# A change to a kernel

A Trainium2 kernel in raw Bass for eight cores. Each change is traced through the code before it is run; then its result is given, and at the end why.

## The inputs

From the reference program:

~~~python
kernel_name = 'mk_recurrent_d1_jaxref_1024_8783a4'
~~~

The reference program's inputs, by name, type and shape, before any split over the cores:

~~~text
L0_attn_x: float32 [8, 4096, 1024]
L0_attn_decay_logit: float32 [1024]
L0_attn_W: float32 [1024, 1024]
L0_attn_b: float32 [1024]
L0_attn_conv_w: float32 [1024, 1, 5]
L0_attn_conv_b: float32 [1024]
L0_ffn_cn_w1: float32 [1024, 1024]
L0_ffn_cn_b1: float32 [1024]
L0_ffn_cn_w2: float32 [1024, 512]
L0_ffn_cn_b2: float32 [512]
L0_ffn_cn_w3: float32 [512, 256]
L0_ffn_cn_b3: float32 [256]
L0_ffn_cn_w4: float32 [256, 1]
L0_ffn_cn_b4: float32 [1]
L0_ffn_gc_w1: float32 [1024, 512]
L0_ffn_gc_b1: float32 [512]
L0_ffn_gc_w2: float32 [512, 256]
L0_ffn_gc_b2: float32 [256]
L0_ffn_gc_w3: float32 [256, 1]
L0_ffn_gc_b3: float32 [1]
L0_ffn_adaptive_range: float32 [1]
~~~

## The kernel

This version passes the check below. Parts that the changes do not touch are left out, as marked.

~~~python
import numpy as np
from contextlib import ExitStack
import concourse.bass as bass
import concourse.mybir as mybir
from concourse.bass_utils import run_bass_kernel_spmd
F32 = mybir.dt.float32
BF16 = mybir.dt.bfloat16
AF = mybir.ActivationFunctionType
ALU = mybir.AluOpType
AX = mybir.AxisListType
P = 128
D = 1024
NCH = D // P
T = 4096
TT = 256
NT = T // TT
NB = T // P
EPS = 1e-5
N_CORES = 8
GROUPS = [(0,), (1,), (2, 3), (4, 5), (6, 7), (8, 9), (10, 11), (12, 13), (14,), (15,)]
def group_of(i):
    return [i in g for g in GROUPS].index(True)
SV_DL = 0
SV_BATT = 8
SV_CONVB = 16
# ... lines 26 to 30 left out
SV_CW = 44
SV_W4 = 84
SV_G3 = 86
SV = 88
def build_nc():
    nc = bass.Bass("TRN2", target_bir_lowering=False)
    xt = nc.dram_tensor("x_t", [NT, P, NCH * TT], F32, kind="ExternalInput").ap()
    xr_h = nc.dram_tensor("x_n", [NT, P, 2 * D], F32, kind="ExternalInput").ap()
    wts_h = nc.dram_tensor("w_ret_t", [4, P, 2 * D], F32, kind="ExternalInput").ap()
    w1_h = nc.dram_tensor("cn_w1", [P, NCH, D], F32, kind="ExternalInput").ap()
    w2_h = nc.dram_tensor("cn_w2", [P, NCH, 512], F32, kind="ExternalInput").ap()
    w3_h = nc.dram_tensor("cn_w3", [P, 4, 256], F32, kind="ExternalInput").ap()
    g1_h = nc.dram_tensor("gc_w1", [P, NCH, 512], F32, kind="ExternalInput").ap()
    g2_h = nc.dram_tensor("gc_w2", [P, 4, 256], F32, kind="ExternalInput").ap()
    sv_h = nc.dram_tensor("svec", [P, SV], F32, kind="ExternalInput").ap()
    sr_h = nc.dram_tensor("srow", [1, 4], F32, kind="ExternalInput").ap()
    yt = nc.dram_tensor("y_t", [NT, P, NCH * TT], F32, kind="ExternalOutput").ap()
    scr = nc.dram_tensor("scr_stats", [NB * 2 * P], F32, kind="Internal").ap()
    uses = [0] * 8
    slot = {}
    held = [None] * 8
    def place(key, bank):
        slot[key] = (bank, uses[bank], held[bank])
        uses[bank] += 1
        held[bank] = key
    held[6] = ("z", 0)
    place(("mr", 0), 4)
    place(("mr", 1), 5)
    for j in range(4):
        place(("u", 0, j), (2 * j) % 6)
        place(("v", 0, j), (2 * j + 1) % 6)
    place(("l2", 0, 0, 0), 2)
    place(("l2", 0, 0, 1), 3)
    place(("l3", 0, 0), 4)
    place(("l4", 0, 0), 5)
    for d in range(4):
        place(("a", 0, d), d)
    place("gz", 4)
    place("g1", 5)
    place("g2", 6)
    place("g3", 7)
    for k in range(NT):
        if k > 0:
            place(("a", k, 1), 1)
            place(("a", k, 2), 5)
            place(("a", k, 3), 6)
        place(("l2", k, 1, 0), 2)
        place(("l2", k, 1, 1), 3)
        place(("l3", k, 1), 4)
        place(("l4", k, 1), 7)
        if k + 1 < NT:
            for j in range(4):
                place(("u", k + 1, j), 2 * j)
                place(("v", k + 1, j), 2 * j + 1)
        if k + 1 < NT:
            place(("l2", k + 1, 0, 0), 0)
            place(("l2", k + 1, 0, 1), 2)
        place(("l2", k, 2, 0), 1)
        place(("l2", k, 2, 1), 3)
        if k + 1 < NT:
            place(("l3", k + 1, 0), 4)
        place(("l3", k, 2), 5)
        if k + 1 < NT:
            place(("l4", k + 1, 0), 6)
            place(("a", k + 1, 0), 0)
        place(("l4", k, 2), 7)
    with ExitStack() as ctx:
        e_ = ctx.enter_context
        def sb(name, shape, dt):
            return e_(nc.sbuf_tensor(name, shape, dt))
        def sem(name):
            return e_(nc.semaphore(name))
        wtsb = sb("wtsb", [P, NCH, D], BF16)
        w1b = sb("w1b", [P, NCH, D], BF16)
        wy = sb("wy", [P, 4, D], BF16)
# ... lines 106 to 122 left out
        ones_f = sb("ones_f", [P, P], F32)
# ... lines 124 to 133 left out
        MR = sb("MR", [P, 512], F32)
        xn = [sb(f"xn{i}", [P, NCH * TT], F32) for i in range(3)]
# ... lines 136 to 138 left out
        Us = sb("Us", [P, NCH, TT], F32)
        Vs = sb("Vs", [P, NCH, TT], F32)
# ... lines 141 to 143 left out
        pre = sb("pre", [P, 4, 2, TT], F32)
        tk = [sb(f"tk{i}", [P, TT], F32) for i in range(3)]
        kt = [sb(f"kt{i}", [P, TT], F32) for i in range(2)]
        al2 = sb("al2", [P, TT], F32)
        be2 = sb("be2", [P, TT], F32)
        al3, be3 = kt
        sv_ = [sb(f"sret{i}", [P, NCH * TT], F32) for i in range(2)]
        Zb = sb("Zb", [P, NCH * TT], F32)
        Ss = sb("Ss", [P, NCH * TT], F32)
        xsum = sb("xsum", [P, 4, TT], BF16)
        xr = [sb(f"xr{i}", [P, NCH * TT], F32) for i in range(2)]
        pb = [e_(nc.psum_tensor(f"pb{i}", [P, 512], F32)) for i in range(8)]
        gw1b = sv_[1][:].bitcast(BF16).rearrange("p (c m) -> p c m", c=NCH)
        ring = [xr[0], xr[1], Zb, Ss, xn[2]]
        z_sb = scanb[:, 0, :]
        spread = scanb[:].rearrange("p c t -> p (c t)")
        ident = Us[:, 0, 0:P]
        def ct(t):
            return t[:].rearrange("p (c t) -> p c t", c=NCH)
        def bl(t):
            return t[:].rearrange("p (b f) -> p b f", b=2)
        def by_tile(t):
            return t[:].rearrange("p (t b) -> p t b", b=2)
        def shared(k):
            return pre[:].rearrange("p a b t -> p (a b) t") if k == 0 else ct(Ss)
        s_small = sem("s_small")
        s_w1 = sem("s_w1")
        s_w2 = sem("s_w2")
        s_w3 = sem("s_w3")
        s_g1 = sem("s_g1")
        s_g2 = sem("s_g2")
        s_wst = [sem(f"s_wst{i}") for i in range(2)]
        s_rl = [sem(f"s_rl{i}") for i in range(5)]
# ... lines 177 to 184 left out
        s_full = [sem(f"s_full{i}") for i in range(8)]
# ... lines 186 to 189 left out
        s_wy = sem("s_wy")
# ... lines 191 to 203 left out
        s_xn = sem("s_xn")
# ... lines 205 to 207 left out
        s_car = sem("s_car")
        s_sv = sem("s_sv")
        s_xs = sem("s_xs")
        s_sh = sem("s_sh")
        s_snap = sem("s_snap")
        s_ku = sem("s_ku")
        s_uv = sem("s_uv")
        s_h1 = [sem(f"s_h1_{i}") for i in range(3)]
        s_h2 = [sem(f"s_h2_{i}") for i in range(3)]
        s_h3 = [sem(f"s_h3_{i}") for i in range(3)]
        s_tk = [sem(f"s_tk{i}") for i in range(3)]
        s_kd = sem("s_kd")
        s_pm = sem("s_pm")
        s_pre = sem("s_pre")
        s_ev = sem("s_ev")
# ... lines 223 to 228 left out
        def emptied(key):
# ... lines 230 to 233 left out
            kind, k = key[0], key[1]
            if kind == "z":
                return s_gd, 1
            if kind == "mr":
                return s_xn, k + 1
            if kind == "u":
                return s_ku, 4 * k + key[2] + 1
            if kind == "v":
                return s_uv, 4 * k + key[2] + 1
            if kind == "l2":
                return s_h2[key[2]], 4 * k + 2 * key[3] + 2
            if kind == "l3":
                return s_h3[key[2]], 2 * k + 2
            if kind == "l4":
                return s_tk[key[2]], k + 1
            return s_ev, 4 * k + key[2] + 1
        @block.sync
        def _(sync):
            sync.dma_start(out=svec[:], in_=sv_h).then_inc(s_small, 16)
            sync.dma_start(out=srb[:], in_=sr_h.broadcast_to([P, 4])).then_inc(s_small, 16)
            def ring_load(i):
                if i >= 5:
                    sync.wait_ge(s_z, i - 4)
                sync.dma_start(out=ring[i % 5][:], in_=xr_h[i]).then_inc(s_rl[i % 5], 16)
            def x_load(k):
                sync.dma_start(out=xn[k % 3][:], in_=xt[k]).then_inc(s_x[k % 3], 16)
            def w_load(i):
                if i >= 2:
                    sync.wait_ge(s_wc, i - 1)
                sync.dma_start(out=sv_[i % 2][:], in_=wts_h[i]).then_inc(s_wst[i % 2], 16)
            def mr_load(k):
                if k >= 3:
                    sync.wait_ge(s_xn, k)
                sync.wait_ge(s_scr, 128)
                sync.dma_start(
                    out=MR[:], in_=scr[k * 512:(k + 1) * 512].partition_broadcast(P)).then_inc(s_mr, 16)
            def mean_spread(k):
                sync.wait_ge(s_mr, 16 * (k - 1))
                sync.dma_start(out=ct(xn[k % 3]), in_=MR[:, 0:TT].unsqueeze(1).broadcast_to([P, NCH, TT])
                               ).then_inc(s_nm[k % 3], 16)
# ... lines 274 to 290 left out
            for h in range(2):
                sync.wait_ge(s_mrT, h + 1)
                dst = scr[h * 4096:(h + 1) * 4096].rearrange("(j i q) -> i j q", i=4, q=32)
                for i in range(4):
                    sync.dma_start(out=dst[i], in_=mrT[h][32 * i:32 * i + 32, :]).then_inc(s_scr, 16)
            mr_load(2)
            for k in range(NT):
                if k + 2 < NT:
                    if k == 0:
                        sync.wait_ge(s_z, 15)
                    else:
                        sync.wait_ge(s_out3, k)
                    mean_spread(k + 2)
                if k + 3 < NT:
                    mr_load(k + 3)
                if k == NT - 1:
                    sync.wait_ge(s_out3, NT - 2)
                    sync.dma_start(out=xn[(NT - 3) % 3][:], in_=xt[NT - 1]).then_inc(s_xl, 16)
                if k >= 1:
                    sync.wait_ge(s_xa[(k - 1) % 2], 16 * ((k - 1) // 2 + 1))
                    sync.dma_start(out=yt[k - 1], in_=xr[(k - 1) % 2][:]).then_inc(s_out[(k - 1) % 2], 16)
            for h in range(2):
                sync.wait_ge(s_fin, NT + h)
                sync.dma_start(
                    out=yt[NT - 1].rearrange("p (g h f) -> p g h f", g=2, h=2)[:, :, h, :],
                    in_=xr[(NT - 1) % 2][:].rearrange("p (g h f) -> p g h f", g=2, h=2)[:, :, h, :]
                ).then_inc(s_out[(NT - 1) % 2], 16)
            sync.wait_ge(s_out[0], 16 * (NT // 2))
            sync.wait_ge(s_out[1], 16 * (NT // 2 + 1))
        @block.gpsimd
        def _(pool):
            pool.dma_start(out=w1b[:], in_=w1_h).then_inc(s_w1, 16)
            pool.memset(ident, 1.0).then_inc(s_id, 1)
            pool.wait_ge(s_id, 1)
# ... lines 325 to 334 left out
            def halo(k):
                if k + 1 < NT:
                    pool.wait_ge(s_xn, k + 2)
                    pool.tensor_copy(out=xnb[k % 2][:, :, TT + 2:TT + 4], in_=ct(xn[(k + 1) % 3])[:, :, 0:2])
                    if k >= 1:
                        pool.wait_ge(s_ev, 4 * k)
                    pool.tensor_copy(out=xnb[(k + 1) % 2][:, :, 0:2],
                                     in_=ct(xn[k % 3])[:, :, TT - 2:TT]).then_inc(s_halo, 1)
                else:
                    pool.wait_ge(s_ev, 4 * (k - 1))
                    pool.memset(xnb[k % 2][:, :, TT + 2:TT + 4], 0.0).then_inc(s_halo, 1)
            def add_x(k):
                pool.wait_ge(s_nm[k % 3], 16 * ((k - 2) // 3 + 1))
                pool.dma_start(out=xn[k % 3][:], in_=xt[k], accum_op=ALU.add).then_inc(s_xc[k % 3], 16)
            def add_residual(k):
                pool.wait_ge(s_fin, k + 1)
                pool.dma_start(out=xr[k % 2][:], in_=xt[k], accum_op=ALU.add).then_inc(s_xa[k % 2], 16)
            pool.memset(xnb[0][:, :, 0:2], 0.0)
            pool.wait_ge(s_r, 2)
# ... lines 354 to 368 left out
        def _(act):
            act.wait_ge(s_small, 32)
            act.activation(out=a_t[:], in_=svec[:, SV_DL:SV_DL + 8], func=AF.Tanh, scale=0.5).then_inc(s_at, 1)
            def filled(key):
                b, before, _ = slot[key]
                act.wait_ge(s_full[b], before + 1)
                return pb[b]
            def root(g):
                a, b = 2 * GROUPS[g][0], 2 * GROUPS[g][-1] + 2
                act.wait_ge(s_ve, g + 1)
                act.activation(out=sd[:, a:b], in_=sd[:, a:b], func=AF.Sqrt).then_inc(s_sq, 1)
            def cast_x(k):
                act.wait_ge(s_xn, k + 1)
                act.activation(out=xnb[k % 2][:, :, 2:TT + 2], in_=ct(xn[k % 3]), func=AF.Copy).then_inc(s_cast, 1)
            def cast_scan(k):
                act.wait_ge(s_scan, k + 1)
                act.activation(out=svb[:], in_=scanb[:], func=AF.Copy).then_inc(s_sv, 1)
            def gelu_u(k, j):
                bank = filled(("u", k, j))
                for m in (0, 1):
                    act.activation(out=h1[1][:, 2 * j + m, :], in_=bank[:, m * TT:(m + 1) * TT], func=AF.Gelu,
                                   bias=svec[:, SV_B1 + 2 * j + m:SV_B1 + 2 * j + m + 1]).then_inc(s_h1[0], 1)
            def snap(k, j):
                act.wait_ge(s_sh, 4 * k + j + 1)
                if k >= 2:
                    act.wait_ge(s_uv, 4 * (k - 1) + j + 1)
                bank = pb[slot[("u", k, j)][0]]
                act.activation(out=shared(k)[:, 2 * j:2 * j + 2, :], in_=bank[:].rearrange("p (c t) -> p c t", c=2),
                               func=AF.Copy).then_inc(s_snap, 1)
            def keep_u(k, j):
                bank = filled(("u", k, j))
                if k >= 1:
                    act.wait_ge(s_pm, 8 * (k - 1) + 4 + j + 1)
                act.activation(out=Us[:, 2 * j:2 * j + 2, :], in_=bank[:].rearrange("p (c t) -> p c t", c=2),
                               func=AF.Copy).then_inc(s_ku, 1)
            def gelu_pre(k, c, j):
                n = 8 * k + 4 * (c - 1) + j
                act.wait_ge(s_pre, n + 1)
                for m in (0, 1):
                    act.activation(out=h1[0][:, 2 * j + m, :], in_=pre[:, n % 4, m, :], func=AF.Gelu,
                                   bias=svec[:, SV_B1 + 2 * j + m:SV_B1 + 2 * j + m + 1]).then_inc(s_h1[c], 1)
            def gelu2(k, c, d):
                bank = filled(("l2", k, c, d))
                for m in (0, 1):
                    e = 2 * d + m
                    act.activation(out=h2[c == 0][:, e, :], in_=bank[:, m * TT:(m + 1) * TT], func=AF.Gelu,
                                   bias=svec[:, SV_B2 + e:SV_B2 + e + 1]).then_inc(s_h2[c], 1)
            def gelu3(k, c):
                bank = filled(("l3", k, c))
                for m in (0, 1):
                    act.activation(out=h3[c == 0][:, m, :], in_=bank[:, m * TT:(m + 1) * TT], func=AF.Gelu,
                                   bias=svec[:, SV_B3 + m:SV_B3 + m + 1]).then_inc(s_h3[c], 1)
            def tanh_k(k, c):
                bank = filled(("l4", k, c))
                act.activation(out=tk[c][:], in_=bank[:, 0:TT], func=AF.Tanh, scale=0.5,
                               bias=half_b[:, 0:1]).then_inc(s_tk[c], 1)
            def evict(k, d):
                bank = filled(("a", k, d))
                if d == 0 and k >= 2:
                    act.wait_ge(s_fin, k - 1)
                for m in (0, 1):
                    e = 2 * d + m
                    a = act.activation(out=ct(sv_[k % 2])[:, e, :], in_=bank[:, m * TT:(m + 1) * TT],
                                       func=AF.Identity, bias=bsum[:, e:e + 1])
                a.then_inc(s_ev, 1)
            def tanh_out(k):
                act.wait_ge(s_out3, k + 1)
                act.activation(out=Zb[:], in_=Zb[:], func=AF.Silu).then_inc(s_tg, 1)
            act.wait_ge(s_set, 1)
            root(0)
# ... lines 439 to 529 left out
        def _(dve):
# ... lines 531 to 544 left out
            def settle(inst):
                inst.then_inc(s_kd, 1)
                n_kd[0] += 1
                dve.wait_ge(s_kd, n_kd[0])
            def stats(g):
                for i in GROUPS[g]:
                    dve.wait_ge(s_rl[i % 5], 16 * (i // 5 + 1))
                    for b in range(2):
                        for h in range(2):
                            n = dve.bn_stats(out=bnst[:, 2 * (i % 2) + b, h, :],
                                             in_=bl(ring[i % 5])[:, b, h * 512:(h + 1) * 512])
                n.then_inc(s_bn, 1)
                dve.wait_ge(s_bn, g + 1)
                for i in GROUPS[g]:
                    for b in range(2):
                        n = dve.bn_aggr(out=stat[:, i, :, b], in_=bnst[:, 2 * (i % 2) + b, :, :])
                n.then_inc(s_ag, 1)
                dve.wait_ge(s_ag, g + 1)
                a, b = GROUPS[g][0], GROUPS[g][-1] + 1
                dve.tensor_scalar(out=by_tile(sd)[:, a:b, :], in0=stat[:, a:b, 1, :], scalar1=float(EPS),
                                  scalar2=None, op0=ALU.add).then_inc(s_ve, 1)
            def inverse(g):
                a, b = GROUPS[g][0], GROUPS[g][-1] + 1
                dve.wait_ge(s_sq, g + 1)
                dve.reciprocal(out=stat[:, a:b, 1, :], in_=by_tile(sd)[:, a:b, :]).then_inc(s_r, 1)
            def turn(h):
                dve.wait_ge(s_r, group_of(8 * h + 7) + 1)
                settle(dve.tensor_scalar(out=stat[:, 8 * h:8 * h + 8, 0, :], in0=stat[:, 8 * h:8 * h + 8, 0, :],
                                         scalar1=-1.0, scalar2=None, op0=ALU.mult))
                dve.transpose(out=mrT[h][:],
                              in_=stat[:, 8 * h:8 * h + 8, :, :].rearrange("p t s b -> p (t s b)")).then_inc(s_mrT, 1)
            def spread_out(k):
                dve.wait_ge(s_id, 2)
                if k == 0:
                    dve.tensor_copy(out=sel[:], in_=ident[:, 0:P:32])
                dve.wait_ge(s_r, group_of(k) + 1)
                for b in range(2):
                    for s in range(2):
                        n = 4 * k + 2 * b + s
                        i = dve.tensor_scalar(out=spread[:, n * P:(n + 1) * P], in0=ident,
                                              scalar1=stat[:, k, s, b:b + 1], scalar2=None, op0=ALU.mult)
                i.then_inc(s_spread, 1)
            def normalise(k):
                if k < 2:
                    x4 = xn[k % 3][:].rearrange("p (c b q) -> p c b q", c=NCH, b=2)
                    dve.wait_ge(s_full[4 + k], slot[("mr", k)][1] + 1)
                    mr4 = pb[4 + k][:].rearrange("p (b s q) -> p b s q", b=2, s=2)
                    dve.wait_ge(s_x[k % 3], 16)
                    dve.tensor_sub(out=x4, in0=x4,
                                   in1=mr4[:, :, 0, :].unsqueeze(1).broadcast_to([P, NCH, 2, P])).then_inc(s_ln1, 1)
                    dve.wait_ge(s_ln1, k + 1)
                    dve.tensor_mul(out=x4, in0=x4,
                                   in1=mr4[:, :, 1, :].unsqueeze(1).broadcast_to([P, NCH, 2, P])).then_inc(s_xn, 1)
                else:
                    dve.wait_ge(s_xc[k % 3], 16 * ((k - 2) // 3 + 1))
                    dve.tensor_mul(out=ct(xn[k % 3]), in0=ct(xn[k % 3]),
                                   in1=MR[:, TT:2 * TT].unsqueeze(1).broadcast_to([P, NCH, TT])).then_inc(s_xn, 1)
            def pair_sum(k):
                dve.wait_ge(s_cast, k + 1)
                if k >= 1:
                    dve.wait_ge(s_sh, 4 * k)
                x = xnb[k % 2]
                dve.tensor_add(out=xsum[:], in0=x[:, 0:4, 2:TT + 2], in1=x[:, 4:8, 2:TT + 2]).then_inc(s_xs, 1)
            def v_part(k, j):
                b, before, _ = slot[("v", k, j)]
                if k >= 1:
                    dve.wait_ge(s_pre, 8 * (k - 1) + 4 + j + 1)
                dve.wait_ge(s_snap, 4 * k + j + 1)
                dve.wait_ge(s_full[b], before + 1)
                dve.tensor_sub(out=Vs[:, 2 * j:2 * j + 2, :], in0=shared(k)[:, 2 * j:2 * j + 2, :],
                               in1=pb[b][:].rearrange("p (c t) -> p c t", c=2)).then_inc(s_uv, 1)
            def scan(k):
                dve.wait_ge(s_xn, max(k + 1, 2))
                if k >= 1:
                    dve.wait_ge(s_sv, k)
                    dve.wait_ge(s_car, k)
                for c in range(NCH):
                    s = dve.tensor_tensor_scan(
                        out=scanb[:, c, :], data0=a_s[:, c:c + 1].broadcast_to([P, TT]),
                        data1=ct(xn[k % 3])[:, c, :], initial=carry[:, c:c + 1], op0=ALU.mult, op1=ALU.add)
                s.then_inc(s_scan, 1)
                dve.wait_ge(s_scan, k + 1)
                dve.tensor_copy(out=carry[:], in_=scanb[:, :, TT - 1]).then_inc(s_car, 1)
            def scale_w(i):
                dve.wait_ge(s_wst[i % 2], 16 * (i // 2 + 1))
                for b in range(2):
                    c = 2 * i + b
                    w = dve.tensor_scalar(out=wtsb[:, c, :], in0=bl(sv_[i % 2])[:, b, :],
                                          scalar1=oma[:, c:c + 1], scalar2=None, op0=ALU.mult)
                w.then_inc(s_wc, 1)
            def pair(t):
                return t[:].unsqueeze(1).broadcast_to([P, 2, TT])
            def whole(t):
                return t[:].unsqueeze(1).broadcast_to([P, NCH, TT])
            def coupling(c):
                return dve.tensor_scalar(out=tk[c][:], in0=tk[c][:], scalar1=c1col[:], scalar2=c0col[:],
                                         op0=ALU.mult, op1=ALU.add)
            def cycle1(k):
                dve.wait_ge(s_tk[0], k + 1)
                settle(coupling(0))
                def mul(j):
                    n = 8 * k + j
                    dve.wait_ge(s_uv, 4 * k + j + 1)
                    if k >= 1:
                        dve.wait_ge(s_h1[2], 8 * (k - 1) + 2 * j + 2)
                    dve.tensor_mul(out=pre[:, n % 4, :, :], in0=pair(tk[0]),
                                   in1=Vs[:, 2 * j:2 * j + 2, :]).then_inc(s_pm, 1)
                def add(j):
                    n = 8 * k + j
                    dve.wait_ge(s_pm, n + 1)
                    dve.wait_ge(s_ku, 4 * k + j + 1)
                    dve.tensor_add(out=pre[:, n % 4, :, :], in0=pre[:, n % 4, :, :],
                                   in1=Us[:, 2 * j:2 * j + 2, :]).then_inc(s_pre, 1)
                mul(0)
                for j in range(4):
                    if j + 1 < 4:
                        mul(j + 1)
                    add(j)
            def cycle2(k):
                dve.wait_ge(s_tk[1], k + 1)
                settle(coupling(1))
                dve.tensor_add(out=be2[:], in0=tk[0][:], in1=tk[1][:])
                settle(dve.tensor_mul(out=kt[0][:], in0=tk[0][:], in1=tk[1][:]))
                settle(dve.tensor_scalar(out=al2[:], in0=kt[0][:], scalar1=-1.0, scalar2=1.0,
                                         op0=ALU.mult, op1=ALU.add))
                def mul(j):
                    n = 8 * k + 4 + j
                    dve.wait_ge(s_h1[1], 8 * k + 2 * j + 2)
                    dve.tensor_mul(out=pre[:, n % 4, :, :], in0=pair(al2), in1=Us[:, 2 * j:2 * j + 2, :])
                    dve.tensor_mul(out=Vs[:, 2 * j:2 * j + 2, :], in0=pair(be2),
                                   in1=Vs[:, 2 * j:2 * j + 2, :]).then_inc(s_pm, 1)
                def add(j):
                    n = 8 * k + 4 + j
                    dve.wait_ge(s_pm, n + 1)
                    dve.tensor_add(out=pre[:, n % 4, :, :], in0=pre[:, n % 4, :, :],
                                   in1=Vs[:, 2 * j:2 * j + 2, :]).then_inc(s_pre, 1)
                mul(0)
                for j in range(4):
                    if j + 1 < 4:
                        mul(j + 1)
                    add(j)
            def coefficients(k):
                dve.wait_ge(s_tk[2], k + 1)
                settle(coupling(2))
                dve.tensor_mul(out=kt[0][:], in0=tk[2][:], in1=be2[:])
                settle(dve.tensor_mul(out=kt[1][:], in0=tk[2][:], in1=al2[:]))
                dve.tensor_sub(out=al3[:], in0=al2[:], in1=kt[0][:])
                settle(dve.tensor_add(out=be3[:], in0=be2[:], in1=kt[1][:]))
            def rotate(k):
                x = xn[k % 3]
                dve.tensor_mul(out=ct(Zb), in0=whole(al3), in1=ct(x))
                dve.wait_ge(s_halo, k + 1)
                dve.wait_ge(s_cast, k + 1)
                dve.tensor_mul(out=ct(x), in0=whole(be3), in1=ct(x)).then_inc(s_zm, 1)
                dve.wait_ge(s_zm, k + 1)
                dve.tensor_add(out=ct(Zb)[:, 0:2, :], in0=ct(Zb)[:, 0:2, :], in1=ct(x)[:, 4:6, :])
                dve.tensor_sub(out=ct(Zb)[:, 2:4, :], in0=ct(Zb)[:, 2:4, :], in1=ct(x)[:, 6:8, :])
                dve.tensor_sub(out=ct(Zb)[:, 4:6, :], in0=ct(Zb)[:, 4:6, :], in1=ct(x)[:, 0:2, :])
                dve.tensor_add(out=ct(Zb)[:, 6:8, :], in0=ct(Zb)[:, 6:8, :],
                               in1=ct(x)[:, 2:4, :]).then_inc(s_out3, 1)
            def rotate_half(k, h):
                x = xn[k % 3]
                u, w = slice(2 * h, 2 * h + 2), slice(4 + 2 * h, 6 + 2 * h)
                both = [ct(b).rearrange("p (g h d) t -> p g h d t", g=2, h=2)[:, :, h, :, :] for b in (Zb, x)]
                def four(b):
                    return b[:].unsqueeze(1).unsqueeze(1).broadcast_to([P, 2, 2, TT])
# ... lines 711 to 719 left out
            def finish_half(k, h):
                dve.wait_ge(s_tg, k + 1 + h)
                dve.wait_ge(s_ev, 4 * k + 4)
                g, s, x, o = [ct(b).rearrange("p (g h d) t -> p g h d t", g=2, h=2)[:, :, h, :, :]
                              for b in (Zb, sv_[k % 2], xn[(k - 2) % 3], xr[k % 2])]
                dve.tensor_mul(out=g, in0=g, in1=s).then_inc(s_f2, 1)
                dve.wait_ge(s_f2, h + 1)
                dve.wait_ge(s_xl, 16)
                dve.wait_ge(s_out[k % 2], 16 * (k // 2))
                dve.tensor_add(out=o, in0=g, in1=x).then_inc(s_fin, 1)
            def finish(k):
                dve.wait_ge(s_tg, k + 1)
                dve.wait_ge(s_ev, 4 * k + 4)
                if k >= 2:
                    dve.wait_ge(s_out[k % 2], 16 * (k // 2))
                dve.tensor_mul(out=xr[k % 2][:], in0=Zb[:], in1=sv_[k % 2][:]).then_inc(s_fin, 1)
            stats(0)
            inverse(0)
            spread_out(0)
            stats(1)
            inverse(1)
            spread_out(1)
            normalise(0)
            dve.wait_ge(s_w1, 16)
            dve.tensor_add(out=wy[:], in0=w1b[:, 0:4, :], in1=w1b[:, 4:8, :]).then_inc(s_wy, 1)
            dve.wait_ge(s_wy, 1)
            dve.tensor_sub(out=w1b[:, 4:6, :], in0=w1b[:, 4:6, :], in1=w1b[:, 0:2, :])
            dve.tensor_sub(out=w1b[:, 2:4, :], in0=w1b[:, 2:4, :], in1=w1b[:, 6:8, :]).then_inc(s_wx, 1)
            pair_sum(0)
            stats(2)
            inverse(2)
            normalise(1)
            v_part(0, 0)
            scan(0)
            for j in range(1, 3):
                v_part(0, j)
            stats(3)
            inverse(3)
            v_part(0, 3)
            scale_w(0)
            scale_w(1)
            stats(4)
            inverse(4)
            turn(0)
            stats(5)
# ... lines 765 to 778 left out
            dve.wait_ge(s_z, NT)
            dve.tensor_copy(out=z_sb, in_=pb[6][:, 0:256]).then_inc(s_gd, 1)
            dve.wait_ge(s_full[4], slot["gz"][1] + 1)
            dve.tensor_scalar(out=gcvb[:], in0=pb[4][:, 0:8], scalar1=pb[4][:, 8:9], scalar2=float(1.0 / T),
                              op0=ALU.add, op1=ALU.mult).then_inc(s_gd, 1)
            dve.wait_ge(s_ga, 3)
            settle(dve.tensor_mul(out=tgf[:, 1:2], in0=tgf[:, 0:1], in1=srb[:, 2:3]))
            dve.tensor_scalar(out=c0col[:], in0=tgf[:, 1:2], scalar1=0.7, scalar2=0.1, op0=ALU.mult, op1=ALU.add)
            settle(dve.tensor_scalar(out=c1col[:], in0=srb[:, 2:3], scalar1=0.3, scalar2=None, op0=ALU.mult))
            for k in range(NT):
# ... lines 789 to 791 left out
                    rotate(k - 1)
                if k + 1 < NT:
                    pair_sum(k + 1)
                cycle2(k)
                if k + 1 < NT:
                    scan(k + 1)
                    for j in range(4):
                        v_part(k + 1, j)
                if k + 2 < NT:
                    normalise(k + 2)
                if k >= 1:
                    finish(k - 1)
            coefficients(NT - 1)
            rotate_half(NT - 1, 0)
# ... lines 806 to 809 left out
        def _(pe):
            def empty(key):
                b, _, before = slot[key]
                if before is not None:
                    pe.wait_ge(*emptied(before))
                return pb[b], s_full[b]
            def z_sum(i):
                pe.wait_ge(s_r, group_of(i) + 1)
                for b in range(2):
                    for q in range(4):
                        n = 2 * i + b
                        m = pe.matmul(out=pb[6][32 * q:32 * q + 32, 0:256],
                                      lhsT=stat[:, i, 1, b:b + 1].broadcast_to([P, 32]),
                                      rhs=bl(ring[i % 5])[:, b, q * 256:(q + 1) * 256],
                                      start=(n == 0), stop=(n == NB - 1))
                m.then_inc(s_z, 1)
            def spread_rows(k):
                bank, full = empty(("mr", k))
                pe.wait_ge(s_spread, k + 1)
                for n in range(4):
                    i = pe.matmul(out=bank[:, n * P:(n + 1) * P], lhsT=ones_f[:],
                                  rhs=spread[:, (4 * k + n) * P:(4 * k + n + 1) * P], start=True, stop=True)
                i.then_inc(full, 1)
            def product(bank, j, parts, first=True, whole_bank=False):
                for m in (0, 1):
                    e = slice((2 * j + m) * P, (2 * j + m + 1) * P)
                    for n, (w, x) in enumerate(parts):
                        i = pe.matmul(out=bank[:, m * TT:(m + 1) * TT], lhsT=w[:, e], rhs=x,
                                      start=(first and n == 0 and not (whole_bank and m == 1)),
                                      stop=(n == len(parts) - 1), skip_group_check=whole_bank)
                return i
            def y_net(k, j):
                bank, full = empty(("v", k, j))
                x = xnb[k % 2]
                product(bank, j, [(wy[:, n, :], x[:, c, 2:TT + 2]) for n, c in enumerate((0, 1, 6, 7))]
                        ).then_inc(full, 1)
            def s_net(k, j):
                bank, _ = empty(("u", k, j))
                if j == 0:
                    pe.wait_ge(s_xs, k + 1)
                product(bank, j, [(w1b[:, c, :], xsum[:, n, :]) for n, c in enumerate((0, 1, 6, 7))],
                        whole_bank=True).then_inc(s_sh, 1)
            def u_net(k, j):
                bank, full = pb[slot[("u", k, j)][0]], s_full[slot[("u", k, j)][0]]
                pe.wait_ge(s_snap, 4 * k + j + 1)
                product(bank, j, [(w1b[:, c, :], xnb[k % 2][:, c, 2:TT + 2]) for c in range(2, 6)],
                        first=False, whole_bank=True).then_inc(full, 1)
            def layer2_half(k, c, d):
                bank, full = empty(("l2", k, c, d))
                for m in (0, 1):
                    e = 2 * d + m
                    for cc in range(NCH):
                        if e == 0 and cc % 2 == 0:
                            pe.wait_ge(s_h1[c], 8 * k + cc + 2)
                        i = pe.matmul(out=bank[:, m * TT:(m + 1) * TT], lhsT=w2b[:, cc, e * P:(e + 1) * P],
                                      rhs=h1[c == 0][:, cc, :], start=(cc == 0), stop=(cc == NCH - 1))
                i.then_inc(full, 1)
            def layer2(k, c):
                layer2_half(k, c, 0)
                layer2_half(k, c, 1)
            def layer3(k, c):
                bank, full = empty(("l3", k, c))
                for m in (0, 1):
                    for cc in range(4):
                        if m == 0 and cc % 2 == 0:
                            pe.wait_ge(s_h2[c], 4 * k + cc + 2)
                        i = pe.matmul(out=bank[:, m * TT:(m + 1) * TT], lhsT=w3b[:, cc, m * P:(m + 1) * P],
                                      rhs=h2[c == 0][:, cc, :], start=(cc == 0), stop=(cc == 3))
                i.then_inc(full, 1)
            def layer4(k, c):
                bank, full = empty(("l4", k, c))
                for cc in range(2):
                    pe.wait_ge(s_h3[c], 2 * k + cc + 1)
                    i = pe.matmul(out=bank[:, 0:TT], lhsT=w4b[:, cc, :], rhs=h3[c == 0][:, cc, :],
                                  start=(cc == 0), stop=(cc == 1))
                i.then_inc(full, 1)
            def attention(k, e):
                key = ("a", k, e // 2)
# ... lines 888 to 895 left out
                    pe.wait_ge(s_halo, k + 1)
                for t in range(5):
                    i = pe.matmul(out=o, lhsT=diag[:, e * 5 + t, :], rhs=xnb[k % 2][:, e, t:t + TT],
                                  start=False, stop=(t == 4))
                if e % 2 == 1:
                    i.then_inc(full, 1)
            pe.wait_ge(s_set, 1)
            spread_rows(0)
            z_sum(0)
            spread_rows(1)
            z_sum(1)
            z_sum(2)
            pe.wait_ge(s_w1, 16)
            pe.wait_ge(s_wy, 1)
            pe.wait_ge(s_cast, 1)
            for j in range(3):
                y_net(0, j)
                s_net(0, j)
            pe.wait_ge(s_wx, 1)
            u_net(0, 0)
            u_net(0, 1)
            z_sum(3)
            y_net(0, 3)
            s_net(0, 3)
            u_net(0, 2)
            u_net(0, 3)
            for i in range(4, 7):
                z_sum(i)
            pe.wait_ge(s_w2, 16)
            layer2(0, 0)
            pe.wait_ge(s_w3, 16)
            layer3(0, 0)
# ... lines 928 to 942 left out
            for h in range(2):
                pe.matmul(out=bank[:, h:NCH:2], lhsT=z_sb[:, h * P:(h + 1) * P], rhs=sel[:], start=True, stop=True)
            pe.matmul(out=bank[:, 8:9], lhsT=ones_f[:], rhs=rmsum[:], start=True, stop=True).then_inc(full, 1)
            bank, full = empty("g1")
            pe.wait_ge(s_gd, 2)
            pe.wait_ge(s_g1, 16)
            for m in range(4):
                for c in range(NCH):
                    i = pe.matmul(out=bank[:, m:m + 1], lhsT=gw1b[:, c, m * P:(m + 1) * P],
                                  rhs=gcvb[:, c:c + 1], start=(c == 0), stop=(c == NCH - 1))
            i.then_inc(full, 1)
            bank, full = empty("g2")
            pe.wait_ge(s_ga, 1)
            pe.wait_ge(s_g2, 16)
            for m in range(2):
                for c in range(4):
                    i = pe.matmul(out=bank[:, m:m + 1], lhsT=gw2b[:, c, m * P:(m + 1) * P],
                                  rhs=gch1b[:, c:c + 1], start=(c == 0), stop=(c == 3))
            i.then_inc(full, 1)
            bank, full = empty("g3")
            pe.wait_ge(s_ga, 2)
            for c in range(2):
                i = pe.matmul(out=bank[:, 0:1], lhsT=gw3b[:, c, :], rhs=gch2b[:, c:c + 1],
                              start=(c == 0), stop=(c == 1))
            i.then_inc(full, 1)
            attention(0, 6)
            attention(0, 7)
# ... lines 970 to 1007 left out
def kernel(**inputs):
    x = np.asarray(inputs["L0_attn_x"], dtype=np.float32)
    W = np.asarray(inputs["L0_attn_W"], dtype=np.float32)
    svec = np.zeros((P, SV), dtype=np.float32)
    def col_layout(v, nch):
        return np.ascontiguousarray(np.asarray(v, dtype=np.float32).reshape(nch, P).T)
# ... lines 1014 to 1029 left out
    def w_layout(w, nch):
        w = np.asarray(w, np.float32)
        return np.ascontiguousarray(w.reshape(nch, P, w.shape[1]).transpose(1, 0, 2))
# ... lines 1033 to 1060 left out
~~~

## The check

Each version is built for the chip and then run in the instruction-level simulator with its race detector on. The run must end, and the outputs must be finite and agree with the reference within bounds. A version can fail by a data race, a semaphore race, a deadlock, NaN or inf, wrong values, a read of memory that it has not written, or a refusal by the build. The simulator fills memory that was never written with NaN and refuses most reads of bytes that still belong to an earlier tile.

## Change 1, to the kernel above

~~~diff
--- before.py
+++ after.py
@@ -54,46 +54,51 @@
         uses[bank] += 1
         held[bank] = key
     held[6] = ("z", 0)
-    place(("mr", 0), 4)
-    place(("mr", 1), 5)
+    place(("mr", 0), 0)
+    place(("mr", 1), 7)
     for j in range(4):
-        place(("u", 0, j), (2 * j) % 6)
-        place(("v", 0, j), (2 * j + 1) % 6)
+        place(("u", 0, j), (0, 2, 4, 0)[j])
+        place(("v", 0, j), 2 * j + 1)
     place(("l2", 0, 0, 0), 2)
-    place(("l2", 0, 0, 1), 3)
-    place(("l3", 0, 0), 4)
-    place(("l4", 0, 0), 5)
-    for d in range(4):
-        place(("a", 0, d), d)
+    place(("l2", 0, 0, 1), 4)
+    place(("l3", 0, 0), 0)
+    place(("l4", 0, 0), 2)
+    place(("a", 0, 0), 4)
+    place(("a", 0, 1), 0)
+    place(("a", 0, 2), 2)
     place("gz", 4)
-    place("g1", 5)
+    place("g1", 0)
     place("g2", 6)
-    place("g3", 7)
+    place("g3", 4)
+    place(("a", 0, 3), 2)
+    r = (0, 2, 4, 6)
     for k in range(NT):
         if k > 0:
-            place(("a", k, 1), 1)
-            place(("a", k, 2), 5)
-            place(("a", k, 3), 6)
-        place(("l2", k, 1, 0), 2)
-        place(("l2", k, 1, 1), 3)
-        place(("l3", k, 1), 4)
-        place(("l4", k, 1), 7)
+            place(("a", k, 1), r[1])
+        place(("l2", k, 1, 0), r[2])
+        place(("l2", k, 1, 1), r[3])
+        if k > 0:
+            place(("a", k, 2), r[0])
+        place(("l3", k, 1), r[2])
+        place(("l4", k, 1), r[3])
+        if k > 0:
+            place(("a", k, 3), r[1])
+        r = r[2:] + r[:2]
         if k + 1 < NT:
             for j in range(4):
-                place(("u", k + 1, j), 2 * j)
+                place(("u", k + 1, j), r[j])
                 place(("v", k + 1, j), 2 * j + 1)
+            place(("l2", k + 1, 0, 0), r[0])
+            place(("l2", k + 1, 0, 1), r[1])
+        place(("l2", k, 2, 0), r[2])
         if k + 1 < NT:
-            place(("l2", k + 1, 0, 0), 0)
-            place(("l2", k + 1, 0, 1), 2)
-        place(("l2", k, 2, 0), 1)
-        place(("l2", k, 2, 1), 3)
+            place(("l3", k + 1, 0), r[0])
+        place(("l2", k, 2, 1), r[3])
         if k + 1 < NT:
-            place(("l3", k + 1, 0), 4)
-        place(("l3", k, 2), 5)
-        if k + 1 < NT:
-            place(("l4", k + 1, 0), 6)
-            place(("a", k + 1, 0), 0)
-        place(("l4", k, 2), 7)
+            place(("l4", k + 1, 0), r[1])
+            place(("a", k + 1, 0), r[0])
+        place(("l3", k, 2), r[2])
+        place(("l4", k, 2), r[3])
     with ExitStack() as ctx:
         e_ = ctx.enter_context
         def sb(name, shape, dt):
@@ -149,23 +154,21 @@
         al3, be3 = kt
         sv_ = [sb(f"sret{i}", [P, NCH * TT], F32) for i in range(2)]
         Zb = sb("Zb", [P, NCH * TT], F32)
-        Ss = sb("Ss", [P, NCH * TT], F32)
         xsum = sb("xsum", [P, 4, TT], BF16)
         xr = [sb(f"xr{i}", [P, NCH * TT], F32) for i in range(2)]
         pb = [e_(nc.psum_tensor(f"pb{i}", [P, 512], F32)) for i in range(8)]
         gw1b = sv_[1][:].bitcast(BF16).rearrange("p (c m) -> p c m", c=NCH)
-        ring = [xr[0], xr[1], Zb, Ss, xn[2]]
+        vs_flat = Vs[:].rearrange("p c t -> p (c t)")
+        ring = [xr[0], xr[1], Zb, vs_flat, xn[2]]
         z_sb = scanb[:, 0, :]
         spread = scanb[:].rearrange("p c t -> p (c t)")
         ident = Us[:, 0, 0:P]
         def ct(t):
             return t[:].rearrange("p (c t) -> p c t", c=NCH)
         def bl(t):
-            return t[:].rearrange("p (b f) -> p b f", b=2)
+            return t[:, :].rearrange("p (b f) -> p b f", b=2)
         def by_tile(t):
             return t[:].rearrange("p (t b) -> p t b", b=2)
-        def shared(k):
-            return pre[:].rearrange("p a b t -> p (a b) t") if k == 0 else ct(Ss)
         s_small = sem("s_small")
         s_w1 = sem("s_w1")
         s_w2 = sem("s_w2")
@@ -211,7 +214,7 @@
         s_sh = sem("s_sh")
         s_snap = sem("s_snap")
         s_ku = sem("s_ku")
-        s_uv = sem("s_uv")
+        s_vr = sem("s_vr")
         s_h1 = [sem(f"s_h1_{i}") for i in range(3)]
         s_h2 = [sem(f"s_h2_{i}") for i in range(3)]
         s_h3 = [sem(f"s_h3_{i}") for i in range(3)]
@@ -238,8 +241,6 @@
                 return s_xn, k + 1
             if kind == "u":
                 return s_ku, 4 * k + key[2] + 1
-            if kind == "v":
-                return s_uv, 4 * k + key[2] + 1
             if kind == "l2":
                 return s_h2[key[2]], 4 * k + 2 * key[3] + 2
             if kind == "l3":
@@ -254,7 +255,7 @@
             def ring_load(i):
                 if i >= 5:
                     sync.wait_ge(s_z, i - 4)
-                sync.dma_start(out=ring[i % 5][:], in_=xr_h[i]).then_inc(s_rl[i % 5], 16)
+                sync.dma_start(out=ring[i % 5][:, :], in_=xr_h[i]).then_inc(s_rl[i % 5], 16)
             def x_load(k):
                 sync.dma_start(out=xn[k % 3][:], in_=xt[k]).then_inc(s_x[k % 3], 16)
             def w_load(i):
@@ -390,10 +391,9 @@
                                    bias=svec[:, SV_B1 + 2 * j + m:SV_B1 + 2 * j + m + 1]).then_inc(s_h1[0], 1)
             def snap(k, j):
                 act.wait_ge(s_sh, 4 * k + j + 1)
-                if k >= 2:
-                    act.wait_ge(s_uv, 4 * (k - 1) + j + 1)
-                bank = pb[slot[("u", k, j)][0]]
-                act.activation(out=shared(k)[:, 2 * j:2 * j + 2, :], in_=bank[:].rearrange("p (c t) -> p c t", c=2),
+                if k >= 1:
+                    act.wait_ge(s_vr, 4 * (k - 1) + j + 1)
+                act.activation(out=pb[slot[("v", k, j)][0]][:], in_=pb[slot[("u", k, j)][0]][:],
                                func=AF.Copy).then_inc(s_snap, 1)
             def keep_u(k, j):
                 bank = filled(("u", k, j))
@@ -605,14 +605,6 @@
                     dve.wait_ge(s_sh, 4 * k)
                 x = xnb[k % 2]
                 dve.tensor_add(out=xsum[:], in0=x[:, 0:4, 2:TT + 2], in1=x[:, 4:8, 2:TT + 2]).then_inc(s_xs, 1)
-            def v_part(k, j):
-                b, before, _ = slot[("v", k, j)]
-                if k >= 1:
-                    dve.wait_ge(s_pre, 8 * (k - 1) + 4 + j + 1)
-                dve.wait_ge(s_snap, 4 * k + j + 1)
-                dve.wait_ge(s_full[b], before + 1)
-                dve.tensor_sub(out=Vs[:, 2 * j:2 * j + 2, :], in0=shared(k)[:, 2 * j:2 * j + 2, :],
-                               in1=pb[b][:].rearrange("p (c t) -> p c t", c=2)).then_inc(s_uv, 1)
             def scan(k):
                 dve.wait_ge(s_xn, max(k + 1, 2))
                 if k >= 1:
@@ -632,6 +624,8 @@
                     w = dve.tensor_scalar(out=wtsb[:, c, :], in0=bl(sv_[i % 2])[:, b, :],
                                           scalar1=oma[:, c:c + 1], scalar2=None, op0=ALU.mult)
                 w.then_inc(s_wc, 1)
+            def halves(bank):
+                return bank[:].rearrange("p (c t) -> p c t", c=2)
             def pair(t):
                 return t[:].unsqueeze(1).broadcast_to([P, 2, TT])
             def whole(t):
@@ -643,23 +637,23 @@
                 dve.wait_ge(s_tk[0], k + 1)
                 settle(coupling(0))
                 def mul(j):
-                    n = 8 * k + j
-                    dve.wait_ge(s_uv, 4 * k + j + 1)
+                    b, before, _ = slot[("v", k, j)]
+                    dve.wait_ge(s_full[b], before + 1)
                     if k >= 1:
                         dve.wait_ge(s_h1[2], 8 * (k - 1) + 2 * j + 2)
-                    dve.tensor_mul(out=pre[:, n % 4, :, :], in0=pair(tk[0]),
-                                   in1=Vs[:, 2 * j:2 * j + 2, :]).then_inc(s_pm, 1)
-                def add(j):
-                    n = 8 * k + j
-                    dve.wait_ge(s_pm, n + 1)
-                    dve.wait_ge(s_ku, 4 * k + j + 1)
-                    dve.tensor_add(out=pre[:, n % 4, :, :], in0=pre[:, n % 4, :, :],
-                                   in1=Us[:, 2 * j:2 * j + 2, :]).then_inc(s_pre, 1)
+                    dve.tensor_mul(out=pre[:, j, :, :], in0=pair(tk[0]), in1=halves(pb[b])).then_inc(s_pm, 1)
+                def add(j, n):
+                    dve.wait_ge(s_pm, 8 * k + j + n)
+                    dve.wait_ge(s_ku, 4 * k + j + n)
+                    p = pre[:, j:j + n, :, :].rearrange("p a b t -> p (a b) t")
+                    dve.tensor_add(out=p, in0=p, in1=Us[:, 2 * j:2 * (j + n), :]).then_inc(s_pre, n)
                 mul(0)
-                for j in range(4):
-                    if j + 1 < 4:
-                        mul(j + 1)
-                    add(j)
+                mul(1)
+                mul(2)
+                add(0, 2)
+                mul(3)
+                add(2, 1)
+                add(3, 1)
             def cycle2(k):
                 dve.wait_ge(s_tk[1], k + 1)
                 settle(coupling(1))
@@ -667,22 +661,31 @@
                 settle(dve.tensor_mul(out=kt[0][:], in0=tk[0][:], in1=tk[1][:]))
                 settle(dve.tensor_scalar(out=al2[:], in0=kt[0][:], scalar1=-1.0, scalar2=1.0,
                                          op0=ALU.mult, op1=ALU.add))
-                def mul(j):
-                    n = 8 * k + 4 + j
-                    dve.wait_ge(s_h1[1], 8 * k + 2 * j + 2)
-                    dve.tensor_mul(out=pre[:, n % 4, :, :], in0=pair(al2), in1=Us[:, 2 * j:2 * j + 2, :])
+                def v_mul(j):
+                    if k >= 1:
+                        dve.wait_ge(s_pre, 8 * k)
                     dve.tensor_mul(out=Vs[:, 2 * j:2 * j + 2, :], in0=pair(be2),
-                                   in1=Vs[:, 2 * j:2 * j + 2, :]).then_inc(s_pm, 1)
-                def add(j):
-                    n = 8 * k + 4 + j
-                    dve.wait_ge(s_pm, n + 1)
-                    dve.tensor_add(out=pre[:, n % 4, :, :], in0=pre[:, n % 4, :, :],
-                                   in1=Vs[:, 2 * j:2 * j + 2, :]).then_inc(s_pre, 1)
-                mul(0)
-                for j in range(4):
-                    if j + 1 < 4:
-                        mul(j + 1)
-                    add(j)
+                                   in1=halves(pb[slot[("v", k, j)][0]])).then_inc(s_vr, 1)
+                def u_mul(j, n):
+                    dve.wait_ge(s_h1[1], 8 * k + 2 * (j + n))
+                    dve.tensor_mul(out=pre[:, j:j + n, :, :].rearrange("p a b t -> p (a b) t"),
+                                   in0=al2[:].unsqueeze(1).broadcast_to([P, 2 * n, TT]),
+                                   in1=Us[:, 2 * j:2 * (j + n), :]).then_inc(s_pm, n)
+                def add(j, n):
+                    dve.wait_ge(s_vr, 4 * k + j + n)
+                    dve.wait_ge(s_pm, 8 * k + 4 + j + n)
+                    p = pre[:, j:j + n, :, :].rearrange("p a b t -> p (a b) t")
+                    dve.tensor_add(out=p, in0=p, in1=Vs[:, 2 * j:2 * (j + n), :]).then_inc(s_pre, n)
+                v_mul(0)
+                v_mul(1)
+                u_mul(0, 2)
+                v_mul(2)
+                v_mul(3)
+                add(0, 2)
+                u_mul(2, 1)
+                u_mul(3, 1)
+                add(2, 1)
+                add(3, 1)
             def coefficients(k):
                 dve.wait_ge(s_tk[2], k + 1)
                 settle(coupling(2))
@@ -741,7 +744,8 @@
             spread_out(1)
             normalise(0)
             dve.wait_ge(s_w1, 16)
-            dve.tensor_add(out=wy[:], in0=w1b[:, 0:4, :], in1=w1b[:, 4:8, :]).then_inc(s_wy, 1)
+            dve.scalar_tensor_tensor(out=wy[:], in0=w1b[:, 0:4, :], scalar=-1.0, in1=w1b[:, 4:8, :],
+                                     op0=ALU.mult, op1=ALU.subtract).then_inc(s_wy, 1)
             dve.wait_ge(s_wy, 1)
             dve.tensor_sub(out=w1b[:, 4:6, :], in0=w1b[:, 4:6, :], in1=w1b[:, 0:2, :])
             dve.tensor_sub(out=w1b[:, 2:4, :], in0=w1b[:, 2:4, :], in1=w1b[:, 6:8, :]).then_inc(s_wx, 1)
@@ -749,13 +753,9 @@
             stats(2)
             inverse(2)
             normalise(1)
-            v_part(0, 0)
             scan(0)
-            for j in range(1, 3):
-                v_part(0, j)
             stats(3)
             inverse(3)
-            v_part(0, 3)
             scale_w(0)
             scale_w(1)
             stats(4)
@@ -795,8 +795,6 @@
                 cycle2(k)
                 if k + 1 < NT:
                     scan(k + 1)
-                    for j in range(4):
-                        v_part(k + 1, j)
                 if k + 2 < NT:
                     normalise(k + 2)
                 if k >= 1:
@@ -839,10 +837,11 @@
                                       stop=(n == len(parts) - 1), skip_group_check=whole_bank)
                 return i
             def y_net(k, j):
-                bank, full = empty(("v", k, j))
+                b = slot[("v", k, j)][0]
+                pe.wait_ge(s_snap, 4 * k + j + 1)
                 x = xnb[k % 2]
-                product(bank, j, [(wy[:, n, :], x[:, c, 2:TT + 2]) for n, c in enumerate((0, 1, 6, 7))]
-                        ).then_inc(full, 1)
+                product(pb[b], j, [(wy[:, n, :], x[:, c, 2:TT + 2]) for n, c in enumerate((0, 1, 6, 7))],
+                        first=False, whole_bank=True).then_inc(s_full[b], 1)
             def s_net(k, j):
                 bank, _ = empty(("u", k, j))
                 if j == 0:
@@ -899,7 +898,12 @@
                                   start=False, stop=(t == 4))
                 if e % 2 == 1:
                     i.then_inc(full, 1)
+            def written(b):
+                pe.matmul(out=pb[b][:], lhsT=ones_f[:], rhs=ones_f[:].unsqueeze(1).broadcast_to([P, 4, P]),
+                          start=True, stop=True)
             pe.wait_ge(s_set, 1)
+            for b in (1, 3, 5):
+                written(b)
             spread_rows(0)
             z_sum(0)
             spread_rows(1)
@@ -909,15 +913,18 @@
             pe.wait_ge(s_wy, 1)
             pe.wait_ge(s_cast, 1)
             for j in range(3):
+                s_net(0, j)
+            for j in range(3):
                 y_net(0, j)
-                s_net(0, j)
             pe.wait_ge(s_wx, 1)
             u_net(0, 0)
             u_net(0, 1)
             z_sum(3)
-            y_net(0, 3)
+            pe.wait_ge(s_xn, 2)
+            written(7)
             s_net(0, 3)
             u_net(0, 2)
+            y_net(0, 3)
             u_net(0, 3)
             for i in range(4, 7):
                 z_sum(i)
~~~

### Trace

1. The hunks, in order.
- Placement table: `("mr", 0)` goes from bank 4 to 0 and `("mr", 1)` from 5 to 7. The v keys take odd banks only. The u, l2, l3, l4, a and g keys now all take even banks, those placed in the loop over `k` rotated through `r`.
- Buffers: `Ss` and `shared` go; `ring[3]` becomes `vs_flat` over `Vs`; `bl` and `ring_load` index with `[:, :]`.
- Semaphores: `s_uv` becomes `s_vr`; the "v" branch of `emptied` goes.
- `snap` copies the u bank into the v bank, PSUM to PSUM.
- `v_part` and its calls go; `halves` is added.
- `cycle1` reads v from PSUM and adds in groups; `cycle2` becomes `v_mul`, `u_mul`, `add`, reading v from PSUM into `Vs`.
- `wy` is negated by `scalar_tensor_tensor`.
- PE: `y_net` accumulates with `first=False` after `s_snap`; `written(b)` fills banks 1, 3, 5 and later 7; the opening order of `s_net` and `y_net` changes.

2. Placement by hand. `held[6]` is ("z", 0). The first two calls give `slot[("mr", 0)] = (0, 0, None)` and `slot[("mr", 1)] = (7, 0, None)`. Then u(0,0) is on bank 0 after mr0, v(0,0) on 1, u(0,1) on 2, v(0,1) on 3, u(0,2) on 4 with before 0, v(0,2) on 5 with before 0, u(0,3) on 0 after u(0,0), and v(0,3) on 7 with before 1. So the first holder of bank 4 is u(0,2), and the first counted user of bank 5 is v(0,2).

3. Who consumes the mr banks? `spread_rows(k)` goes through `empty(("mr", k))`, so it follows the table: it writes pb[0] and increments `s_full[0]` for k = 0, and writes pb[7] and increments `s_full[7]` for k = 1. The consumer is `normalise`, which sits between the `snap` hunk and the `pair_sum` hunk. The hunk headers there, `-390,10 +391,9` and then `-605,14 +605,6`, leave everything between untouched. It still says `dve.wait_ge(s_full[4 + k], slot[("mr", k)][1] + 1)` and `mr4 = pb[4 + k][:]`. Only the count comes from the slot; the bank is the literal 4 + k. The old table had mr on 4 and 5, so the literal agreed with it. Now `normalise(0)` waits for `s_full[4]` to reach 1 and would read pb[4].

4. Can anything raise `s_full[4]` before that wait? `s_full[b]` is raised by PE with the bank's counted users. PE's printed opening, after `s_set`, runs as follows: `written` on 1, 3, 5, whose matmul carries no increment; `spread_rows(0)` raising `s_full[0]`; `z_sum(0)` raising `s_z`; `spread_rows(1)` raising `s_full[7]`; `z_sum(1)` and `z_sum(2)` raising `s_z`. Then come `pe.wait_ge(s_w1, 16)`, `pe.wait_ge(s_wy, 1)` and `pe.wait_ge(s_cast, 1)`. The first increment of `s_full[4]` belongs to `u_net(0, 2)`, well after these three waits.

5. Where do those waits get their increments? `s_wy` is raised by DVE's `scalar_tensor_tensor` into `wy`, which stands in DVE program order after `normalise(0)`. `s_cast` is raised by `cast_x(0)`, which waits `act.wait_ge(s_xn, k + 1)`, that is 1, and `s_xn` first rises at the end of `normalise(0)`. `s_w1` comes from a pool DMA and is not in the circle.

   So DVE stops in `normalise(0)` on `s_full[4] >= 1`, PE stops before its first `s_net` on `s_wy >= 1`, and each needs the other. An engine's own queue does not pass a wait that stands in front, and the Trainium skill's PSUM page describes the VectorE queue as strict FIFO and matmuls as starting in program order. There is no way round on either side.

6. Does DVE really reach that wait? `stats(0)`, `inverse(0)` and `spread_out(0)` need `s_rl`, `s_sq`, `s_id` and `s_r`. `stats(1)` needs `s_rl[1]` and the next ACT `root`; part of ACT's main order is left out. If DVE stopped earlier, the run would be no better. The printed lines give no reason for an earlier stop, since ring entries 0 and 1 are still xr[0] and xr[1].

   `x_load(0)` supplies `s_x[0]`, but its wait comes after the `s_full[4]` wait, so it does not matter here.

7. Is an earlier fault met in the few instructions that do run? `written` uses `ones_f` for both operands, fp32, out `[P, 512]`, rhs `[P, 4, P]`, which is 512 moving columns and one 2 KiB bank; that is within the skill's limit. Banks 1, 3 and 5 have no other user at that point. `spread_rows` writes banks 0 and 7 while z_sum writes bank 6, all on PE, so no second engine touches those banks. `ring[3]` is `Vs`, loaded by DMA and read by `stats(2)` and `z_sum(3)`; its next loads wait `s_z`. No overlap arises before the stop.

8. The remaining places, briefly.
- Does removing the "v" branch in `emptied` misroute a wait? A key placed after v on an odd bank would fall to the `s_ev` line. After the opening mr1, banks 1, 3, 5 and 7 hold only v keys, and `y_net` does not call `empty`, so no such key exists.
- `snap` writes the v bank by ACT in fp32 and `y_net` waits `s_snap`. `written` has set the bits, and the skill says ACT writes leave them alone, so the flagless matmuls add onto the seed. The negated `wy` makes this the sum product minus y, the old `v_part` value.
- `snap` at k >= 1 waits `s_vr` at 4(k-1)+j+1, the increment of `v_mul(j)` at k-1. For k = 1, j = 0 that is 1; for k = 15, j = 3 it is 60. `cycle1`'s read of the same bank comes earlier on DVE and completes before its add and the later steps.
- `v_mul` reads one PSUM operand, so the one-PSUM-input rule holds. It waits `s_pre` at 8k before rewriting `Vs`, the last add of cycle k-1.
- `add(0, 2)` raises `s_pre` by 2, and `gelu_pre` waits n+1, so the totals still come to 8 per k.
- `Vs` as ring[3] is finished before `cycle2(0)`, because DVE waits `s_z` at NT first.
- `written(7)` waits `s_xn` at 2; this is after the stop and is never reached. `normalise(1)` has the same literal and would wait on `s_full[5]`, first raised by `y_net(0, 2)`.

9. Weighing. The stale `4 + k` in `normalise` against the moved mr slots is met on every schedule, because it rests on program order and not on timing: DVE needs an increment that PE can issue only after DVE moves on. Had the wait passed, pb[4] would have been read without mean rows in it, but that read comes after the wait. The other printed lines hold. The left-out parts of `attention`, `emptied` and ACT's order do not feed `s_full[4]` before PE's three waits in the printed structure. The forecast is a run that hangs at the start, with DVE and PE waiting on each other.

Verdict before the run: it deadlocks (chance of passing: 3 in 100).

### Result

The version deadlocked.

~~~text
DeadlockException: Deadlock detected!
simulate(): machine quiescent with 5 timeline(s) still parked — deadlock:
  Core 0: PE waits for DVE, DVE waits for PE.
  Core 0: PE is stuck at I-4001 (EventSemaphore, just before kernel.py:819): s_r (Sem147) is 2 and must be >= 3. DVE I-2290 (Reciprocal, kernel.py:569) would add 1, but comes 30 instructions after I-2260, where DVE is stuck; 7 more instructions would add to it.
  Core 0: DVE is stuck at I-2260 (EventSemaphore, just before kernel.py:593): s_full4 (Sem133) is 0 and must be >= 1. PE I-4113 (Matmult, kernel.py:835) would add 1, but comes 112 instructions after I-4001, where PE is stuck; 83 more instructions would add to it.
  Core 0: PL is stuck at I-265 (EventSemaphore, just before kernel.py:339): s_xn (Sem155) is 0 and must be >= 2. DVE I-2264 (TensorTensor, kernel.py:596) would add 1, but comes 4 instructions after I-2260, where DVE is stuck; 15 more instructions would add to it.
  Core 0: ACT is stuck at I-397 (EventSemaphore, just before kernel.py:383): s_xn (Sem155) is 0 and must be >= 1. DVE I-2264 (TensorTensor, kernel.py:596) would add 1, but comes 4 instructions after I-2260, where DVE is stuck; 15 more instructions would add to it.
  Core 0: SP is stuck at I-61 (EventSemaphore, just before kernel.py:258): s_z (Sem150) is 2 and must be >= 3. PE I-4009 (Matmult, kernel.py:819) would add 1, but comes 8 instructions after I-4001, where PE is stuck; 13 more instructions would add to it.
~~~

## Trying a fix

Steps 3 to 5 found this: DVE needs `s_full4` at 1, now 0, in `normalise(0)`. PE stops earlier than step 4 says, in `z_sum(2)`, where `s_r` is 2 and needs 3. The patch takes the bank from `slot`; other printed literals, such as `pb[6]` and gz's 4, still match.

~~~diff
--- before.py
+++ after.py
@@ -588,6 +588,7 @@
                 if k < 2:
                     x4 = xn[k % 3][:].rearrange("p (c b q) -> p c b q", c=NCH, b=2)
-                    dve.wait_ge(s_full[4 + k], slot[("mr", k)][1] + 1)
-                    mr4 = pb[4 + k][:].rearrange("p (b s q) -> p b s q", b=2, s=2)
+                    b, before, _ = slot[("mr", k)]
+                    dve.wait_ge(s_full[b], before + 1)
+                    mr4 = pb[b][:].rearrange("p (b s q) -> p b s q", b=2, s=2)
                     dve.wait_ge(s_x[k % 3], 16)
                     dve.tensor_sub(out=x4, in0=x4,
~~~

`normalise` now waits for `s_full[0]` and `s_full[7]` at 1, both raised by `spread_rows` before `z_sum(2)`, and reads those banks. `s_net(0, 0)` and `written(7)` wait for `s_xn`, so neither bank is overwritten early. The patch adds no count and no space. The risk is a hidden fault in the seeded v banks, in the left-out order of ACT, or in a left-out literal for g1 or g3. The printed waits hold, so a pass is likelier. Chance of passing: 80 in 100.

The patched version passed the check.

The pass confirms that both row banks are read where the table puts them; it was not run on a chip. It shows no fault in the seeded v banks or in the left-out ACT order. The patch cures the fault: the wait and the read both follow `slot`. It gives up no overlap and no part of the change, and the one edit also mends `normalise(1)`. No other printed place needs mending.

## Why change 1 failed

A consumer has to read the bank that its producer wrote, behind a wait that covers that write; in `normalise` this is a wait on that bank's semaphore. Taking both from the producer's `slot` entry keeps them together when the table moves; a literal, such as gz's 4, is correct only while the table agrees with it. Here the count alone came from `slot`. The old table placed mr 0 and 1 on banks 4 and 5, so `4 + k` named the right bank by agreement and not by construction.

The rule comes from the code's order, each engine taking its stream in turn. The hang page of the Trainium skill lists unsatisfiable semaphore waits as a cause of hangs, so a chip would hang too (not run).

The trace in hindsight. Step 3 decided it: the literal `4 + k` in `normalise` against the moved mr slots.

Step 4 is false in counting `z_sum(2)` among matmuls that run before the three waits: `group_of(2)` is 2, and the third increment of `s_r` comes from `inverse(2)`, after `normalise(0)` on DVE. Step 5, "PE stops before its first `s_net` on `s_wy >= 1`", is false for the same reason. The `s_wy` and `s_cast` circle is real but is never reached.

Step 6 is wrong that `stats(1)` needs the next ACT `root`: that wait, on `s_sq`, stands in `inverse(1)`. Step 6 left ACT's unseen order open; the result shows that DVE did reach the `s_full[4]` wait. Step 8's second literal case, `normalise(1)` on `s_full[5]`, is real, was not reached, and is removed by the same repair. The patched version leaves the other accesses of step 8 unchanged and passes, which agrees with what that step says of them.

To carry over. When a change moves keys in a bank placement table, look through the unchanged consumers for literal bank or semaphore indices that agreed with the old table only by coincidence. Then follow each parked engine's queue to its first blocked wait, counting group-indexed waits such as `group_of(i) + 1`.
